# A change to a kernel

A Trainium2 kernel in Tile for eight cores. Each change is traced through the code before it is run; then its result is given, and at the end why.

## The inputs

From the reference program:

~~~python
kernel_name = 'mk_prb_d1_jaxref_r8_989fe9'
_drawn_inputs = setup_float32
def setup_float32(seed: int=0):
    np.random.seed(seed)
    _w = jnp.asarray
    def _L0_attn_setup():
        import jax, jax.numpy as jnp
        import numpy as np
        H = 16
        TOPK_RATIO = 0.05
        LN_EPS = 1e-05
        def _layernorm(t, gamma, beta):
            mu = t.mean(-1, keepdims=True)
            var = t.var(-1, keepdims=True)
            return (t - mu) * jax.lax.rsqrt(var + LN_EPS) * gamma + beta
        key = jax.random.key(0)
        ks = jax.random.split(key, 4)
        B, N, C = (2, 256, 128)
        x = jax.random.normal(ks[0], (B, N, C), dtype=jnp.float32)
        Wqkv = jax.random.normal(ks[1], (3 * C, C), dtype=jnp.float32) * (1.0 / np.sqrt(C))
        Wproj = jax.random.normal(ks[2], (C, C), dtype=jnp.float32) * (1.0 / np.sqrt(C))
        return {'x': x, 'Wqkv': Wqkv, 'bqkv': jnp.zeros((3 * C,), jnp.float32), 'q_gamma': jnp.ones((C // H,), jnp.float32), 'q_beta': jnp.zeros((C // H,), jnp.float32), 'k_gamma': jnp.ones((C // H,), jnp.float32), 'k_beta': jnp.zeros((C // H,), jnp.float32), 'alpha': jnp.full((H,), 0.5, jnp.float32), 'Wproj': Wproj, 'bproj': jnp.zeros((C,), jnp.float32)}
    _L0_attn_in = _L0_attn_setup()
    def _L0_ffn_setup():
        import jax, jax.numpy as jnp
        import numpy as np
        NUM_OPS, B, T, D = (8, 8, 64, 128)
        key = jax.random.key(0)
        k1, k2, k3, k4 = jax.random.split(key, 4)
        x = jax.random.normal(k1, (B, T, D), dtype=jnp.float32)
        W = jax.random.normal(k2, (NUM_OPS, D, D), dtype=jnp.float32) * 0.02
        b = jnp.zeros((NUM_OPS, D), dtype=jnp.float32)
        logits = 0.001 * jax.random.normal(k3, (NUM_OPS,), dtype=jnp.float32)
        u = jax.random.uniform(k4, (NUM_OPS,), dtype=jnp.float32, minval=1e-06, maxval=1.0 - 1e-06)
        return {'x': x, 'W': W, 'b': b, 'logits': logits, 'u': u}
    _L0_ffn_in = _L0_ffn_setup()
    _d = {'L0_attn_x': _L0_attn_in['x'], 'L0_attn_Wqkv': _L0_attn_in['Wqkv'], 'L0_attn_bqkv': _L0_attn_in['bqkv'], 'L0_attn_q_gamma': _L0_attn_in['q_gamma'], 'L0_attn_q_beta': _L0_attn_in['q_beta'], 'L0_attn_k_gamma': _L0_attn_in['k_gamma'], 'L0_attn_k_beta': _L0_attn_in['k_beta'], 'L0_attn_alpha': _L0_attn_in['alpha'], 'L0_attn_Wproj': _L0_attn_in['Wproj'], 'L0_attn_bproj': _L0_attn_in['bproj'], 'L0_ffn_W': _L0_ffn_in['W'], 'L0_ffn_b': _L0_ffn_in['b'], 'L0_ffn_logits': _L0_ffn_in['logits'], 'L0_ffn_u': _L0_ffn_in['u']}
    _x0 = _d['L0_attn_x']
    _d['L0_attn_x'] = jax.random.normal(jax.random.fold_in(jax.random.key(0), 1), (32, 256, 128), dtype=_x0.dtype)
    del _x0
    return _d
def setup_float32(seed=0):
    import zlib
    import numpy as np
    out = dict(_drawn_inputs(seed))
    spreads = {'L0_attn_bqkv': (0.0, 0.1),
     'L0_attn_q_gamma': (1.0, 0.2),
     'L0_attn_q_beta': (0.0, 0.1),
     'L0_attn_k_gamma': (1.0, 0.2),
     'L0_attn_k_beta': (0.0, 0.8),
     'L0_attn_alpha': (0.5, 0.6),
     'L0_attn_bproj': (0.0, 0.1),
     'L0_ffn_b': (0.0, 0.1)}
    factors = {}
    for name, (base, spread) in spreads.items():
        noise = np.random.default_rng([zlib.crc32(name.encode()), seed]).standard_normal(out[name].shape)
        drawn = base * np.exp(spread * noise) if base else spread * noise
        out[name] = jnp.asarray(drawn.astype(out[name].dtype))
    for name, factor in factors.items():
        out[name] = (out[name] * factor).astype(out[name].dtype)
    return out
def setup_inputs():
    return {k: jnp.asarray(v).astype(jnp.bfloat16) for k, v in setup_float32(0).items()}
~~~

## The kernel

This version passes the check below. Parts that the changes do not touch are left out, as marked.

~~~python
import itertools
import numpy as np
import ml_dtypes
import concourse.bass as bass
from concourse import mybir
F32, F16, BF16, F32R, U16 = mybir.dt.float32, mybir.dt.float16, mybir.dt.bfloat16, mybir.dt.float32r, mybir.dt.uint16
ALU = mybir.AluOpType
AF = mybir.ActivationFunctionType
AX = mybir.AxisListType
NB = 4
SCALE = 1.0 / float(np.sqrt(8.0))
EPS = 1e-5
def input_shard_spec():
    return {"L0_attn_x": (("core_a", "core_b", "hbm"), None, None)}
def kernel(tc, ins, outs):
    nc = tc.nc
    V, A, G, T, S = nc.vector, nc.scalar, nc.gpsimd, nc.tensor, nc.sync
    x, out = ins["L0_attn_x"], outs[0]
    blk = (np.arange(128)[:, None] // 8 == np.arange(128)[None, :] // 8).astype(np.float32)
    eye = np.eye(128, dtype=np.float32)
    sel = np.zeros((128, 4, 128), np.float32)
    for g in range(4):
        for j in range(4):
            for d in range(8):
                sel[32 * g + 8 * j + d, j, 32 * g + d] = 1.0
    selq = sel.copy()
    for g in range(4):
        selq[:, :, 32 * g + 16:32 * g + 24] = sel[:, :, 32 * g:32 * g + 8]
    one_rows = np.zeros((128, 1), np.float32)
    for g in range(4):
        one_rows[32 * g + 8:32 * g + 11] = 1.0
    c16 = nc.inline_tensor(np.concatenate([eye, eye - blk / 8, blk], 1).astype(np.float16), name="c16")
    cs16 = nc.inline_tensor(np.stack([sel, selq], 1).reshape(128, 1024).astype(np.float16), name="cs16")
    c32 = nc.inline_tensor(np.concatenate([one_rows, np.tile(np.arange(8, dtype=np.float32), (128, 1))], 1), name="c32")
    pad = np.zeros((128, 2, 4, 32), np.float32)
    for j in range(4):
        for a, val in enumerate((1.0, 1e-8)):
            pad[:, a, j, 8 * j:8 * j + 8] = val
    cbf = nc.inline_tensor(pad.reshape(128, 256).astype(ml_dtypes.bfloat16), name="cbf")
    with (
        tc.sbuf_pool(name="const", bufs=1) as cp,
        tc.sbuf_pool(name="batch", bufs=2) as bp,
        tc.sbuf_pool(name="work", bufs=4) as wp,
        tc.psum_pool(name="ps", bufs=1) as pp,
        tc.tile_pool(name="dram", bufs=1, space=bass.MemoryType.DRAM) as dp,
    ):
        xts = [cp.tile([128, 2, 128], BF16, name=f"xt{b}") for b in range(NB)]
        S.dma_start(out=xts[0][:], in_=x[0].rearrange("(p t) c -> p t c", t=2))
        wq = cp.tile([128, 3, 128], BF16, name="wq")
        A.dma_start(out=wq[:], in_=ins["L0_attn_Wqkv"].rearrange("(s o) c -> o s c", s=3))
        k16 = cp.tile([128, 3, 128], F16, name="k16")
        S.dma_start(out=k16[:], in_=c16[:, :].rearrange("p (a b) -> p a b", a=3))
        ident, cmat, bmask = k16[:, 0, :], k16[:, 1, :], k16[:, 2, :]
        A.preload_act_table_set("natural_log_exp_and_others")
        rw = cp.tile([1, 640], BF16, name="rw")
        off, o = {}, 0
        for nm in ("L0_attn_bqkv", "L0_attn_q_gamma", "L0_attn_k_gamma", "L0_attn_q_beta", "L0_attn_k_beta",
                   "L0_attn_alpha", "L0_attn_bproj", "L0_ffn_logits", "L0_ffn_u"):
            n = ins[nm].shape[0]
            off[nm] = (o, n)
            o += n
        def row(nm, lo=0, n=None):
            a, m = off[nm]
            return rw[0:1, a + lo:a + lo + (m if n is None else n)]
        def load_row(eng, nm):
            eng.dma_start(out=row(nm), in_=ins[nm][:].unsqueeze(0))
        load_row(S, "L0_attn_bqkv")
        bavg = cp.tile([128, 128], F32R, name="bavg")
        kc32 = cp.tile([128, 9], F32, name="kc32")
        for nm in ("L0_attn_k_gamma", "L0_attn_k_beta", "L0_attn_q_gamma", "L0_attn_q_beta"):
            load_row(S, nm)
        S.dma_start(out=kc32[:], in_=c32[:, :])
        onerow, iota = kc32[:, 0:1], kc32[:, 1:9]
        ksel = cp.tile([128, 2, 4, 128], F16, name="ksel")
        S.dma_start(out=ksel[:], in_=cs16[:, :].rearrange("p (a j c) -> p a j c", a=2, j=4))
        S.dma_start(out=xts[1][:], in_=x[1].rearrange("(p t) c -> p t c", t=2))
        wp_ = cp.tile([128, 128], BF16, name="wp_")
        S.dma_start(out=wp_[:], in_=ins["L0_attn_Wproj"][:, :])
        load_row(S, "L0_attn_alpha")
        onesp = cp.tile([128, 2, 4, 32], BF16, name="onesp")
        S.dma_start(out=onesp[:], in_=cbf[:, :].rearrange("p (a j c) -> p a j c", a=2, j=4))
        for nm in ("L0_ffn_logits", "L0_ffn_u", "L0_attn_bproj"):
            load_row(S, nm)
        wb = cp.tile([128, 8, 128], BF16, name="wb")
        S.dma_start(out=wb[:], in_=ins["L0_ffn_W"].rearrange("n d e -> d n e"))
        fb = cp.tile([8, 128], BF16, name="fb")
        S.dma_start(out=fb[:], in_=ins["L0_ffn_b"][:, :])
        for b in range(2, NB):
            S.dma_start(out=xts[b][:], in_=x[b].rearrange("(p t) c -> p t c", t=2))
        epst = cp.tile([128, 1], F32, name="epst")
        V.memset(epst[:], EPS)
        onec = cp.tile([128, 1], F32, name="onec")
        V.memset(onec[:], 1.0)
        ones = cp.tile([1, 256], BF16, name="ones")
        V.memset(ones[:], 1.0)
        KP = cp.tile([128, 4, 256], F16, name="KP")
        QP = [cp.tile([128, 4, 256], F16, name=f"QP{b}") for b in range(2)]
        QTM = [cp.tile([128, 2, 4, 4, 32], F16, name=f"QTM{b}") for b in range(2)]
        VP = [cp.tile([128, 2, 16, 32], BF16, name=f"VP{b}") for b in range(2)]
        VS = [cp.tile([128, 2, 132], BF16, name=f"VS{b}") for b in range(2)]
        KE = [[cp.tile([128, 4, 256], F16, name=f"KE{b}{g}") for g in range(4)] for b in range(2)]
        KT = [[cp.tile([128, 4, 256], F16, name=f"KT{b}{g}") for g in range(4)] for b in range(2)]
        KD = [[cp.tile([128, 4, 128], F16, name=f"KD{b}{g}") for g in range(4)] for b in range(2)]
        KN = cp.tile([128, 4, 128], F16, name="KN")
        B8 = [cp.tile([128, 2, 4, 9], F32, name=f"B8{b}") for b in range(3)]
        for t_ in B8:
            V.memset(t_[:], 3.0e38)
        idr = cp.tile([128, 2, 128], F32R, name="idr")
        def zero(t_):
            G.memset(t_[:].rearrange("p j n -> p (j n)").bitcast(F32), 0.0)
        def zero_set(b):
            G.memset(QTM[b][:], 0.0)
            G.memset(VP[b][:], 0.0)
            G.memset(VS[b][:], 1.0)
# ... lines 115 to 127 left out
        wqk = cp.tile([128, 256], F16, name="wqk")
        bqk = cp.tile([128, 2], BF16, name="bqk")
        bqc = cp.tile([128, 2], F32, name="bqc")
        bqr = cp.tile([1, 256], F16, name="bqr")
        wv = cp.tile([128, 128], BF16, name="wv")
        gb = cp.tile([128, 4], F32, name="gb")
        pw = pp.tile([128, 512], F32, name="pw", tag="st", bufs=4)
        pc = pp.tile([128, 16], F32, name="pc", tag="st", bufs=4)
        pb = pp.tile([1, 256], F32, name="pb", tag="sc", bufs=3)
        def first_consts():
            T.matmul(pw[:, 0:128], lhsT=wq[:, 0, :], rhs=cmat, start=True, stop=True)
            T.matmul(pw[:, 128:256], lhsT=wq[:, 1, :], rhs=cmat, start=True, stop=True)
            T.matmul(pw[:, 256:384], lhsT=wq[:, 2, :], rhs=ident, start=True, stop=True)
            for i in range(2):
                T.matmul(pc[:, i:i + 1], lhsT=row("L0_attn_bqkv", 128 * i, 128), rhs=ones[0:1, 0:1], start=True, stop=True)
            A.copy(out=wqk[:], in_=pw[:, 0:256])
            A.copy(out=bqk[:], in_=pc[:, 0:2])
            A.activation(bavg[:], bmask, AF.Copy, scale=0.125)
        def more_consts():
            T.matmul(pc[:, 8:10], lhsT=cmat, rhs=bqk[:], start=True, stop=True)
            A.copy(out=bqc[:], in_=pc[:, 8:10])
            rx = cp.tile([1, 4, 16, 8], BF16, name="rx")
            V.tensor_copy(rx[:], row("L0_attn_q_gamma", 0, 32).rearrange("p (i d) -> p i d", i=4).unsqueeze(2).to_broadcast([1, 4, 16, 8]))
            for i in range(4):
                T.matmul(pc[:, 2 + i:3 + i], lhsT=rx[0:1, i].rearrange("p a d -> p (a d)"), rhs=ones[0:1, 0:1], start=True, stop=True)
            V.tensor_copy(gb[:], pc[:, 2:6])
        def more_consts2():
            for i, c in enumerate((1.0, -1.0)):
                A.activation(idr[:, i, :], ident, AF.Copy, scale=c)
            A.copy(out=wv[:], in_=pw[:, 256:384])
            for i in range(2):
                T.matmul(pb[:, 128 * i:128 * i + 128], lhsT=bqk[:, i:i + 1], rhs=cmat, start=True, stop=True)
            A.copy(out=bqr[:], in_=pb[:])
        late = {}
        def late_consts():
            pw2 = pp.tile([128, 512], F32, name="ms", tag="st", bufs=4)
            T.matmul(pw2[:, 0:128], lhsT=wp_[:], rhs=ident, start=True, stop=True)
            wpt = cp.tile([128, 128], BF16, name="wpt")
            A.copy(out=wpt[:], in_=pw2[:, 0:128])
            al = cp.tile([128, 6], F32, name="al")
            ax = cp.tile([1, 16, 8], BF16, name="ax")
            G.tensor_copy(ax[:], row("L0_attn_alpha").unsqueeze(2).to_broadcast([1, 16, 8]))
            yield 3
            pa = pp.tile([128, 32], F32, name="pa", tag="st", bufs=4)
            T.matmul(pa[:, 0:1], lhsT=ax[:].rearrange("p a d -> p (a d)"), rhs=ones[0:1, 0:1], start=True, stop=True)
            T.matmul(pa[:, 8:16], lhsT=ones[:, 0:128], rhs=row("L0_ffn_logits"), start=True, stop=True)
            T.matmul(pa[:, 16:24], lhsT=ones[:, 0:128], rhs=row("L0_ffn_u"), start=True, stop=True)
            lu = cp.tile([128, 2, 8], F32, name="lu")
            A.copy(out=lu[:].rearrange("p a b -> p (a b)"), in_=pa[:, 8:24])
            alb = cp.tile([128, 1], F32, name="alb")
            A.copy(out=alb[:], in_=pa[:, 0:1])
            yield 2
            A.activation(al[:, 0:1], alb[:], AF.Abs)
            A.activation(al[:, 2:3], alb[:], AF.Sign)
            A.activation(al[:, 1:2], al[:, 0:1], AF.Exp, scale=-1.0)
            lnu = cp.tile([128, 8], F32, name="lnu")
            A.activation(lnu[:], lu[:, 1, :], AF.Ln)
            lm = cp.tile([128, 8], F32, name="lm")
            V.max(out=lm[:], in_=lu[:, 0, :])
            yield 2
            G.tensor_scalar(al[:, 1:2], al[:, 1:2], 1.0, 0.0, op0=ALU.mult, op1=ALU.add)
            A.activation(al[:, 3:4], al[:, 1:2], AF.Ln, bias=onec[:])
            A.activation(al[:, 3:4], al[:, 3:4], AF.Exp, scale=-1.0)
            el = cp.tile([128, 8], F32, name="el")
            A.activation(el[:], lu[:, 0, :], AF.Exp, bias=lm[:, 0:1], scale=-1.0)
            yield 2
            G.tensor_scalar(al[:, 3:4], al[:, 3:4], -0.5, al[:, 2:3], op0=ALU.add, op1=ALU.mult)
            G.tensor_scalar(al[:, 4:5], al[:, 3:4], 1.0, 0.5, op0=ALU.mult, op1=ALU.add)
            G.tensor_scalar(al[:, 5:6], al[:, 3:4], -1.0, 0.5, op0=ALU.mult, op1=ALU.add)
            late.update(wpt=wpt, a=al[:, 4:5], na=al[:, 5:6])
            sc = cp.tile([128, 8], F32, name="sc")
            G.tensor_tensor(sc[:], el[:], lnu[:], op=ALU.mult)
            yield 3
            sm = cp.tile([128, 8], F32, name="sm")
            V.max(out=sm[:], in_=sc[:])
            si = cp.tile([128, 8], mybir.dt.uint32, name="si")
            V.max_index(out=si[:], in_max=sm[:], in_values=sc[:])
            yield
            sif = cp.tile([128, 1], F32, name="sif")
            V.tensor_copy(sif[:], si[:, 0:1])
            yield
            oh = cp.tile([128, 8], F32, name="oh")
            V.tensor_scalar(oh[:], iota, sif[:], None, op0=ALU.is_equal)
            oh16 = cp.tile([128, 8], F16, name="oh16")
            V.tensor_scalar(oh16[:], iota, sif[:], None, op0=ALU.is_equal)
            yield
            po = pp.tile([8, 128], F16, name="po", tag="st", bufs=4)
            T.transpose(po[:], oh16[:], ident)
            ohT = cp.tile([8, 128], BF16, name="ohT")
            A.copy(out=ohT[:], in_=po[:])
            wsel = cp.tile([128, 128], F32, name="wsel")
            wtmp = cp.tile([128, 128], F32, name="wtmp")
            G.tensor_scalar(wsel[:], wb[:, 0, :], oh[:, 0:1], 1.0, op0=ALU.mult, op1=ALU.mult)
            for i in range(1, 8):
                if i % 2:
                    yield
                G.tensor_scalar(wtmp[:], wb[:, i, :], oh[:, i:i + 1], 1.0, op0=ALU.mult, op1=ALU.mult)
                G.tensor_tensor(wsel[:], wsel[:], wtmp[:], op=ALU.add)
            wf = cp.tile([128, 128], BF16, name="wf")
            G.tensor_copy(wf[:], wsel[:])
            late.update(wf=wf, ohT=ohT)
        st = {}
        every = [cp.tile([128, 8, 256], BF16, name=f"every{b}") for b in range(NB)]
        def prologue(b):
            s = st[b] = {}
            xt = xts[b]
            E0 = b == 0
            W = 1 if E0 else 2
            W1 = 1 if b == NB - 1 else 2
            W3 = 2 if b == NB - 1 else 3
            bs = bp.tile([128, 2, 6], F32, name="bs")
            mv = bp.tile([128, 2, 2], F32, name="mv")
# ... lines 240 to 244 left out
            rs = bp.tile([128, 2], F32, name="rs")
            A.activation(rs[:], mv[:, :, 1], AF.Ln, bias=epst[:])
            A.activation(rs[:], rs[:], AF.Exp, scale=-0.5)
            yield W
            nm = bp.tile([128, 2], F32, name="nm")
            V.scalar_tensor_tensor(nm[:], mv[:, :, 0], -1.0, rs[:], op0=ALU.mult, op1=ALU.mult)
            xn = bp.tile([128, 2, 128], F16, name="xn")
            for t in range(2):
                (V if E0 else G).tensor_scalar(xn[:, t, :], xt[:, t, :], rs[:, t:t + 1], nm[:, t:t + 1], op0=ALU.mult, op1=ALU.add)
            yield W if b < 2 else 3
            pt = pp.tile([128, 2, 128], F16, name="pt", tag="st", bufs=4)
            xnT = s["xnT"] = bp.tile([128, 256], F16, name="xnT", bufs=4)
# ... lines 257 to 260 left out
            pq = pp.tile([128, 2, 256], F32, name="pq", tag="st", bufs=4)
            sq = bp.tile([128, 2, 256], F32R, name="sq", bufs=1)
            rq = bp.tile([128, 2, 256], F32, name="rq", bufs=1)
            qn = bp.tile([128, 2, 256], F32, name="qn", bufs=1)
            q3 = bp.tile([128, 640], F16, name="q3")
            qk = q3[:, 0:512].rearrange("p (i n) -> p i n", i=2)
            def affine(eng, i):
                eng.tensor_scalar(qk[:, i, :], qn[:, i, :], gb[:, i:i + 1], gb[:, 2 + i:3 + i], op0=ALU.mult, op1=ALU.add)
            if E0:
# ... lines 270 to 274 left out
                pv = pp.tile([128, 2, 256], F32, name="pv", tag="st", bufs=4)
                for i in (1, 0):
                    T.matmul(pv[:, i, :], lhsT=bavg[:], rhs=sq[:, i, :], start=True, stop=True)
                for i in (1, 0):
                    A.activation(rq[:, i, :], pv[:, i, :], AF.Ln, bias=epst[:])
                    A.activation(rq[:, i, :], rq[:, i, :], AF.Exp, scale=-0.5)
                yield W
                for i in (1, 0):
                    V.scalar_tensor_tensor(qn[:, i, :], pq[:, i, :], bqc[:, i:i + 1], rq[:, i, :], op0=ALU.add, op1=ALU.mult)
                    affine(V, i)
                yield W
            else:
                qc = bp.tile([128, 2, 256], F32, name="qc", bufs=1)
                for i in (1, 0):
                    T.matmul(pq[:, i, :], lhsT=wqk[:, 128 * i:128 * i + 128], rhs=xnT[:], start=True, stop=False)
                    T.matmul(pq[:, i, :], lhsT=bqr[:, 128 * i:128 * i + 128], rhs=ones[:], start=False, stop=True)
                A.activation(sq[:], pq[:], AF.Square)
                A.copy(out=qc[:], in_=pq[:])
                yield W
                pv = pp.tile([128, 2, 256], F32, name="pv", tag="st", bufs=4)
                for i in (1, 0):
                    T.matmul(pv[:, i, :], lhsT=bavg[:], rhs=sq[:, i, :], start=True, stop=True)
                A.activation(rq[:], pv[:], AF.Ln, bias=epst[:])
                A.activation(rq[:], rq[:], AF.Exp, scale=-0.5)
                yield W
                for i in (1, 0):
                    G.tensor_tensor(qn[:, i, :], qc[:, i, :], rq[:, i, :], op=ALU.mult)
                    affine(G, i)
                    if i:
                        G.tensor_scalar(q3[:, 512:640], q3[:, 256:384], -1.0, 1.0, op0=ALU.mult, op1=ALU.mult)
                yield W
            def pad_out(i, j0, n, eng=A):
                pz = pp.tile([128, 2, 256], F32, name="pz", tag="st", bufs=4)
                for k in range(n):
                    T.matmul(pz[:, k, :], lhsT=ksel[:, 1 - i, j0 + k, :], rhs=qk[:, i, :], start=True, stop=True)
                dst = (KP if i else QP[0])[:, j0:j0 + n, :]
                if i:
                    A.activation(dst, pz[:, 0:n, :], AF.Identity, bias=onerow)
                elif eng is V:
                    V.tensor_copy(dst, pz[:, 0:n, :])
                else:
                    A.copy(out=dst, in_=pz[:, 0:n, :])
            def negate(eng, j0, n):
                eng.tensor_scalar(KN[:, j0:j0 + n, :], KP[:, j0:j0 + n, 0:128], -1.0, 1.0, op0=ALU.mult, op1=ALU.mult)
            def spread(first):
                if first:
                    for g in range(4):
                        lo = 32 * g
                        S.dma_start(out=KD[0][g][lo:lo + 8], in_=KP[lo:lo + 8, :, 128:256])
                        S.dma_start(out=KD[0][g][lo + 16:lo + 24], in_=KN[lo:lo + 8])
                for g in range(4):
                    lo = 32 * g
                    rows = 9 if first else 11
                    S.dma_start(out=(KE if first else KT)[0][g][lo:lo + rows], in_=KP[lo:lo + rows])
            if E0:
# ... lines 330 to 341 left out
                pad_out(0, 2, 2)
                spread(False)
            else:
                D = dp.tile([128, 640], F16, name=f"D{b}")
                S.dma_start(out=D[:], in_=q3[:])
                def fill(dst, g, lo, c0, c1):
                    S.dma_start(out=dst[32 * g + lo:32 * g + lo + 8],
                                in_=D[32 * g:32 * g + 32, c0:c1].rearrange("(j d) n -> d j n", j=4))
# ... lines 350 to 361 left out
            ptk = pp.tile([128, 2, 2, 128], F16, name="ptk", tag="st", bufs=4)
            for t in range(2):
                for i in range(2):
                    T.transpose(ptk[:, t, i, :], qk[:, i, 128 * t:128 * t + 128], ident)
            tks = bp.tile([128, 2, 2, 128], F16, name="tks")
            A.copy(out=tks[:], in_=ptk[:])
            yield W3
            qtm = QTM[b % 2]
            for t in range(2):
                G.tensor_copy(qtm[:, t, :, :, 0:8].rearrange("p j g d -> p g j d"),
                              tks[:, t, 0, :].rearrange("p (g j d) -> p g j d", g=4, j=4))
            mx = bp.tile([128, 64], F16, name="mx")
            tk = tks[:].rearrange("p t i (h d) -> p (t i h) d", d=8)
            V.tensor_reduce(mx[:], tk, axis=AX.X, op=ALU.max)
            ls = bp.tile([128, 64, 8], F16, name="ls", bufs=1)
            yield W1
            G.tensor_tensor(ls[:], tk, mx[:].unsqueeze(2).to_broadcast([128, 64, 8]), op=ALU.subtract)
            pvv = pp.tile([128, 2, 128], F32, name="pvv", tag="st", bufs=4)
            for t in range(2):
                T.matmul(pvv[:, t, :], lhsT=xnT[:, 128 * t:128 * t + 128], rhs=wv[:], start=True, stop=False)
                T.matmul(pvv[:, t, :], lhsT=ones[:, 0:128], rhs=row("L0_attn_bqkv", 256, 128), start=False, stop=True)
            vs, vp = VS[b % 2], VP[b % 2]
            A.copy(out=vs[:, :, 0:128], in_=pvv[:])
            yield W3
            ex = bp.tile([128, 2, 2, 128], F16, name="ex")
            A.activation(ex[:], ls[:].rearrange("p (t i h) d -> p t i (h d)", t=2, i=2), AF.Exp)
            yield W3
            for t in range(2):
                a = vp[:, t]
                dst = bass.AP(a.tensor, a.offset, [list(a.ap[0]), [128, 4], [40, 4], [1, 8]])
                G.tensor_copy(dst, vs[:, t, 0:128].rearrange("p (g j d) -> p g j d", g=4, j=4))
            sk = bp.tile([128, 2, 16], F32, name="sk")
            V.tensor_reduce(sk[:], ex[:, :, 1, :].rearrange("p t (h d) -> p t h d", d=8), axis=AX.X, op=ALU.add)
            pe = pp.tile([128, 2, 128], F16, name="pe", tag="st", bufs=4)
            for t in range(2):
                T.transpose(pe[:, t, :], ex[:, t, 0, :], ident)
            eqT = bp.tile([128, 256], F16, name="eqT")
            A.copy(out=eqT[:], in_=pe[:])
            yield W1
            A.activation(sk[:], sk[:], AF.Ln)
            A.activation(sk[:], sk[:], AF.Exp, scale=-1.0)
            yield W1
            kf = bp.tile([128, 2, 16, 8], F16, name="kf")
            for t in range(2):
                G.tensor_tensor(kf[:, t], ex[:, t, 1, :].rearrange("p (h d) -> p h d", d=8),
                                sk[:, t, :].unsqueeze(2).to_broadcast([128, 16, 8]), op=ALU.mult)
            yield W3
            pkv = pp.tile([128, 132], F32, name="pkv", tag="st", bufs=4)
            for t in range(2):
                T.matmul(pkv[:, 0:129], lhsT=kf[:, t].rearrange("p h d -> p (h d)"), rhs=vs[:, t, 0:129], start=(t == 0), stop=(t == 1))
            kvs = bp.tile([128, 132], F32, name="kvs")
            A.copy(out=kvs[:, 0:129], in_=pkv[:, 0:129])
            yield W1
            kvb = bp.tile([128, 128], BF16, name="kvb")
            ks = bp.tile([128, 1], F32, name="ks")
            ksb = bp.tile([128, 128], F16, name="ksb")
# ... lines 418 to 423 left out
            pl = pp.tile([128, 2, 256], F32, name="pl", tag="st", bufs=4)
            T.matmul(pl[:, 0, :], lhsT=kvb[:], rhs=eqT[:], start=True, stop=True)
            T.matmul(pl[:, 1, :], lhsT=ksb[:], rhs=eqT[:], start=True, stop=True)
            rl = bp.tile([128, 256], F32, name="rl", bufs=1)
            A.activation(rl[:], pl[:, 1, :], AF.Ln)
            A.activation(rl[:], rl[:], AF.Exp, scale=-1.0)
            pls = bp.tile([128, 256], F32, name="pls", bufs=1)
            A.activation(pls[:], pl[:, 0, :], AF.Copy, scale=late["na"])
            yield 2
            ol = s["ol"] = bp.tile([128, 256], F32, name="ol", bufs=3)
            G.tensor_tensor(ol[:], pls[:], rl[:], op=ALU.mult)
        U = {}
        NU = 4 * NB
        NH = 4 * NU
        def diff(n, cnt=2):
# ... lines 439 to 442 left out
            pd = pp.tile([128, 2, 2, 128], F32, name="dd", tag="st", bufs=4)
# ... lines 444 to 454 left out
            r = wp.tile([128, cnt, 2, 128], F32R, name=f"r{cnt}", bufs=4)
# ... lines 456 to 458 left out
        def scores(n):
# ... lines 460 to 462 left out
            if g == 0:
                U[u] = dict(m8=wp.tile([128, 2, 4, 16], F32, name="m8"), es={})
            ps = U[u]["ps", g] = pp.tile([128, 2, 256], F32, name="sc", tag="sc", bufs=3)
# ... lines 466 to 474 left out
        def topk(n, other=()):
            u, g = divmod(n, 4)
            ps, m8, b8 = U[u].pop(("ps", g)), U[u]["m8"], B8[u % 3]
            other = iter(other)
            full = n < 2
            w = 256 if full else 128
            s2 = wp.tile([128, 2, w], F32, name=f"s2{w}", bufs=2 if full else 4)
            if full:
                V.memset(b8[:, :, g, 1:9], -3.0e38)
            for t in range(2):
                V.max(out=m8[:, t, g, 0:8], in_=ps[:, t, 0:w])
                next(other, None)
            for t in range(2):
                V.match_replace(out=s2[:, t, :], in_to_replace=m8[:, t, g, 0:8], in_values=ps[:, t, 0:w], imm_value=-3.0e38)
                next(other, None)
            for t in range(2 if not full else 0):
                V.max(out=b8[:, t, g, 1:9], in_=ps[:, t, 128:256])
                next(other, None)
            for t in range(2):
                V.max(out=m8[:, t, g, 8:16], in_=s2[:, t, :])
                next(other, None)
            for _ in other:
                pass
        def early_v(u, g0=0, g1=4):
            b, j = divmod(u, 4)
            v1, q8 = U[u]["m8"][:, :, g0:g1, 0], QTM[b % 2][:, :, j, g0:g1, 8]
            pm = [wp.tile([128, 2, g1 - g0], F32, name=f"pm{k}") for k in range(2)]
            V.tensor_scalar(q8, v1, -1.0, None, op0=ALU.mult)
            yield
            for k, c in enumerate((4e-6, -4e-6)):
                V.scalar_tensor_tensor(pm[k][:], v1, c, q8, op0=ALU.mult, op1=ALU.subtract)
            yield
            c0 = U[u]["c0", g0] = wp.tile([128, 2, g1 - g0], F32, name="c0")
            V.tensor_tensor(c0[:], pm[0][:], pm[1][:], op=ALU.max)
        def stats(u, g0=0, g1=4):
            b, j = divmod(u, 4)
            n = g1 - g0
            m8, b8, qtm = U[u]["m8"][:], B8[u % 3][:], QTM[b % 2]
            q8, q9, q10 = (qtm[:, :, j, g0:g1, r] for r in (8, 9, 10))
            mn = wp.tile([128, 2, n, 2, 7], F32, name="mn")
            if n == 4:
                av = bass.AP(m8.tensor, m8.offset + 11, [list(m8.ap[0]), [16, 8], [1, 2], [-1, 7]])
                bv = bass.AP(b8.tensor, b8.offset, [list(b8.ap[0]), [9, 8], [0, 2], [1, 7]])
                V.tensor_tensor(mn[:].rearrange("p t g c i -> p (t g) c i"), av, bv, op=ALU.min)
                yield
            for t in range(2 if n < 4 else 0):
                av = bass.AP(m8.tensor, m8.offset + 64 * t + 16 * g0 + 11, [list(m8.ap[0]), [16, n], [1, 2], [-1, 7]])
                bv = bass.AP(b8.tensor, b8.offset + 36 * t + 9 * g0, [list(b8.ap[0]), [9, n], [0, 2], [1, 7]])
                V.tensor_tensor(mn[:, t], av, bv, op=ALU.min)
                yield
            vw = U[u]["vw", g0] = wp.tile([128, 2, n, 2], F32, name="vw")
            V.tensor_reduce(vw[:], mn[:], axis=AX.X, op=ALU.max)
            yield
            sm = U[u]["sm", g0] = wp.tile([128, 2, n], F32, name="sm")
            V.tensor_tensor(sm[:], vw[:, :, :, 0], vw[:, :, :, 1], op=ALU.add)
        def stats2(u, g0=0, g1=4):
            b, j = divmod(u, 4)
            n = g1 - g0
            q8, q9, q10 = (QTM[b % 2][:, :, j, g0:g1, r] for r in (8, 9, 10))
            sm = U[u].pop(("sm", g0))
            c0 = U[u].pop(("c0", g0))
            w = wp.tile([128, 2, n], F32, name="w")
            V.scalar_tensor_tensor(q9, sm[:], -0.5, c0[:], op0=ALU.mult, op1=ALU.add)
            V.scalar_tensor_tensor(w[:], sm[:], -0.5, c0[:], op0=ALU.mult, op1=ALU.add)
            yield
            V.tensor_tensor(q10, w[:], q9, op=ALU.subtract)
        def stats_t(u, g0=0, g1=4):
            b, j = divmod(u, 4)
            qtm = QTM[b % 2]
            lo, hi = 32 * g0, 32 * g1
            pqa = pp.tile([128, 2, 128], F16, name="pqa", tag="st", bufs=4)
            for t in range(2):
                T.transpose(pqa[lo:hi, t, :], qtm[:, t, j, g0:g1].rearrange("p g r -> p (g r)"), ident)
            if g0 == 0:
                U[u]["qa"] = wp.tile([128, 256], F16, name="qa", bufs=3)
            A.copy(out=U[u]["qa"][lo:hi, :], in_=pqa[lo:hi].rearrange("p t n -> p (t n)"))
        def keys(n, rows):
            u, g = divmod(n, 4)
            b, j = divmod(u, 4)
            qa = U[u]["qa"]
            if u == NU - 1:
                return (KE if rows == 9 else KT)[b % 2][g][32 * g:32 * g + rows, j, :], qa[32 * g:32 * g + rows, :]
            return (KE if rows == 9 else KT)[b % 2][g][:, j, :], qa[:]
        def wexp(n):
            u, g = divmod(n, 4)
            kp, qa = keys(n, 9)
            pE = pp.tile([128, 2, 256], F32, name="st", tag="st", bufs=4)
            for mh in range(2):
                T.matmul(pE[:, mh, :], lhsT=kp[:, 128 * mh:128 * mh + 128], rhs=qa, start=True, stop=True)
            e = wp.tile([128, 2, 256], F16, name="e", bufs=16)
            A.activation(e[:], pE[:], AF.Exp, scale=SCALE)
            U[u]["es"][g] = [e]
        def wsel_(n, on_dve, tag="st"):
            u, g = divmod(n, 4)
            kp, qa = keys(n, 11)
            pT = pp.tile([128, 2, 256], F32, name=tag, tag=tag, bufs=4 if tag == "st" else 3)
            for mh in range(2):
                T.matmul(pT[:, mh, :], lhsT=kp[:, 128 * mh:128 * mh + 128], rhs=qa, start=True, stop=True)
            em = wp.tile([128, 2, 256], F16, name="em", bufs=12)
            e = U[u]["es"][g][0]
            if on_dve:
                V.scalar_tensor_tensor(em[:], pT[:], 0.0, e[:], op0=ALU.is_ge, op1=ALU.mult)
            else:
                sg = wp.tile([128, 2, 256], U16, name="sg", bufs=6)
                A.activation(sg[:], pT[:], AF.Sign)
                G.tensor_tensor(em[:].bitcast(U16), e[:].bitcast(U16), sg[:], op=ALU.mult)
            U[u]["es"][g].append(em)
        def av_mm(u, mh, heads=range(4)):
            b, j = divmod(u, 4)
            if "av" not in st[b]:
                st[b]["av"] = pp.tile([128, 2, 256], F32, name="av", tag="av", bufs=1)
            av, es = st[b]["av"], U[u]["es"]
            plan = (("v", 1, 0), (0, 1, 1), (1, 0, 1))
            for k in range(3):
                for g in heads:
                    which, src, slot = plan[k]
                    lhsT = VP[b % 2][:, mh, 4 * g + j, :] if which == "v" else onesp[:, which, j, :]
                    last = j == 3 and mh == 1 and k != 1
                    T.matmul(av[32 * g:32 * g + 32, slot, :], lhsT=lhsT, rhs=es[g][src][:, mh, :],
                             start=(j == 0 and mh == 0 and k == 0), stop=last, skip_group_check=True)
        def epilogue(b, cc):
            s = st[b]
            av = s["av"]
            tail = b == NB - 1
            pf = None
            def proj_pre():
                nonlocal pf
                pf = pp.tile([128, 2, 128], F32, name="pf", tag="st", bufs=4)
                for t in range(2):
                    T.matmul(pf[:, t, :], lhsT=s["xnT"][:, 128 * t:128 * t + 128], rhs=late["wf"][:], start=(t == 0), stop=False, skip_group_check=True)
                    T.matmul(pf[:, t, :], lhsT=ident, rhs=xts[b][:, t, :], start=False, stop=False, skip_group_check=True)
                    T.matmul(pf[:, t, :], lhsT=late["ohT"][:], rhs=fb[:], start=False, stop=False, skip_group_check=True)
                    T.matmul(pf[:, t, :], lhsT=ones[:, 0:128], rhs=row("L0_attn_bproj"), start=False, stop=False, skip_group_check=True)
            if tail:
                proj_pre()
                yield
            rd = bp.tile([128, 256], F32, name="rd", bufs=1)
            A.activation(rd[:], av[:, 1, :], AF.Ln)
            A.activation(rd[:], rd[:], AF.Exp, scale=-1.0)
            if not tail:
                an = bp.tile([128, 256], F32, name="an", bufs=1)
                A.activation(an[:], av[:, 0, :], AF.Copy, scale=late["a"])
            yield
            o1 = bp.tile([128, 256], F32, name="o1", bufs=1)
            oT = bp.tile([128, 256], BF16, name="oT")
            if tail:
                V.scalar_tensor_tensor(o1[:], av[:, 0, :], late["a"], rd[:], op0=ALU.mult, op1=ALU.mult)
                V.tensor_tensor(oT[:], o1[:], s["ol"][:], op=ALU.add)
            else:
                G.tensor_tensor(o1[:], an[:], rd[:], op=ALU.mult)
                G.tensor_tensor(oT[:], o1[:], s["ol"][:], op=ALU.add)
            yield
            yield
            if not tail:
                proj_pre()
            for t in range(2):
                T.matmul(pf[:, t, :], lhsT=oT[:, 128 * t:128 * t + 128], rhs=late["wpt"][:], start=False, stop=True, skip_group_check=True)
            fin = bp.tile([128, 2, 128], BF16, name="fin")
            A.copy(out=fin[:], in_=pf[:])
            cc.remote_dma_broadcast_einops(every[b][:], fin[:].rearrange("p t c -> p (t c)"), remote_sem=cc.sems[b], repeat="R p f -> S p R f")
            cc.wait_inc(cc.sems[b], 16, acquire=[every[b][:]])
            S.dma_start(out=out.rearrange("(r b) (p t) c -> b p r (t c)", b=NB, t=2)[b], in_=every[b][:])
        LU = NU - 1
        e_at, t_at, a_at = {}, {}, {}
        for n in range(4 * LU - 8):
            e_at.setdefault(n + (7 if n < 40 else 6), []).append(n)
            t_at.setdefault(n + (9 if n < 40 else 7), []).append(n)
        for u in range(LU - 3):
            a_at.setdefault(4 * u + (14 if u < 10 else 12), []).append((u, 0))
            a_at.setdefault(4 * u + (15 if u < 10 else 13), []).append((u, 1))
# ... lines 645 to 651 left out
        with (
            tc.manual_schedule(),
            tc.collective(replica_groups=[list(range(8))], shared_outs=[e[:] for e in every], sems=NB) as cc,
        ):
            pro0, pro1 = prologue(0), prologue(1)
# ... lines 657 to 673 left out
            for i in range(NH):
# ... lines 675 to 680 left out
                if i in (28, 44, 58):
                    gens.append([epilogue(i // 16 - 1, cc), i])
                if i == 8:
                    gens.append([late_consts(), i])
                if i % 2 and i + 6 < NH:
                    diff(i + 5)
                for item in list(gens):
                    if item[1] == i:
                        try:
                            step = next(item[0]) or 1
                            item[1] = i + (1 if item[0] is pro1 and i < 4 else step)
                        except StopIteration:
                            gens.remove(item)
                ch = itertools.chain
                if g == 0 and u == LU:
                    topk(i, ch(early_v(u - 1), stats(u - 1), stats2(u - 1)))
                elif g == 0 and u:
                    topk(i, ch(early_v(u - 1), stats(u - 1)))
                elif g == 1 and u and u < LU:
                    topk(i, stats2(u - 1))
                elif u == LU and g == 2:
                    topk(i, ch(early_v(u, 0, 2), stats(u, 0, 2), stats2(u, 0, 2)))
                else:
                    topk(i)
                for n in e_at.get(i, []):
                    wexp(n)
                for n in t_at.get(i, []):
                    wsel_(n, False)
                for a in a_at.get(i, []):
                    av_mm(*a)
                if u == LU:
                    if g == 0:
                        stats_t(u - 1)
                    elif g == 2:
                        stats_t(u, 0, 2)
                elif g == (1 if u > 10 else 2) and u:
                    stats_t(u - 1)
            for gen, _ in gens:
                for _ in gen:
                    pass
            n0 = 4 * LU
            for _ in ch(early_v(LU, 2, 4), stats(LU, 2, 4), stats2(LU, 2, 4)):
                pass
            for n in (n0 - 1, n0, n0 + 1):
                wsel_(n, True, "sc")
            stats_t(LU, 2, 4)
            av_mm(LU - 2, 0)
            for n in (n0 + 2, n0 + 3):
                wexp(n)
            for n in (n0 + 2, n0 + 3):
                wsel_(n, True)
            av_mm(LU - 2, 1)
            epi = epilogue(NB - 1, cc)
            next(epi)
            av_mm(LU - 1, 0)
            av_mm(LU - 1, 1)
            for hs in ((0, 1), (2, 3)):
                for mh in range(2):
                    av_mm(LU, mh, hs)
            for _ in epi:
                pass
~~~

## The check

Each version is built for the chip and then run in the instruction-level simulator with its race detector on. The run must end, and the outputs must be finite and agree with the reference within bounds. A version can fail by a data race, a semaphore race, a deadlock, NaN or inf, wrong values, a read of memory that it has not written, or a refusal by the build. The simulator fills memory that was never written with NaN and refuses most reads of bytes that still belong to an earlier tile. Tile gives a tile its slot at its first write; tiles of one tag take their slots in the order in which the code first writes them, while other ready work may be reordered; a deadlock over slots is found when the kernel is built.

## Change 1, to the kernel above

~~~diff
--- before.py
+++ after.py
@@ -31,7 +31,9 @@
         one_rows[32 * g + 8:32 * g + 11] = 1.0
     c16 = nc.inline_tensor(np.concatenate([eye, eye - blk / 8, blk], 1).astype(np.float16), name="c16")
     cs16 = nc.inline_tensor(np.stack([sel, selq], 1).reshape(128, 1024).astype(np.float16), name="cs16")
-    c32 = nc.inline_tensor(np.concatenate([one_rows, np.tile(np.arange(8, dtype=np.float32), (128, 1))], 1), name="c32")
+    nexp = np.kron(np.eye(32, dtype=np.float32), -np.ones((1, 8), np.float32))
+    cn16 = nc.inline_tensor(np.concatenate([nexp, nexp], 0).astype(np.float16), name="cn16")
+    c32 = nc.inline_tensor(one_rows, name="c32")
     pad = np.zeros((128, 2, 4, 32), np.float32)
     for j in range(4):
         for a, val in enumerate((1.0, 1e-8)):
@@ -55,7 +57,7 @@
         rw = cp.tile([1, 640], BF16, name="rw")
         off, o = {}, 0
         for nm in ("L0_attn_bqkv", "L0_attn_q_gamma", "L0_attn_k_gamma", "L0_attn_q_beta", "L0_attn_k_beta",
-                   "L0_attn_alpha", "L0_attn_bproj", "L0_ffn_logits", "L0_ffn_u"):
+                   "L0_attn_alpha", "L0_ffn_logits", "L0_ffn_u"):
             n = ins[nm].shape[0]
             off[nm] = (o, n)
             o += n
@@ -66,25 +68,25 @@
             eng.dma_start(out=row(nm), in_=ins[nm][:].unsqueeze(0))
         load_row(S, "L0_attn_bqkv")
         bavg = cp.tile([128, 128], F32R, name="bavg")
-        kc32 = cp.tile([128, 9], F32, name="kc32")
+        kc32 = cp.tile([128, 1], F32, name="kc32")
         for nm in ("L0_attn_k_gamma", "L0_attn_k_beta", "L0_attn_q_gamma", "L0_attn_q_beta"):
             load_row(S, nm)
         S.dma_start(out=kc32[:], in_=c32[:, :])
-        onerow, iota = kc32[:, 0:1], kc32[:, 1:9]
+        onerow = kc32[:, 0:1]
         ksel = cp.tile([128, 2, 4, 128], F16, name="ksel")
         S.dma_start(out=ksel[:], in_=cs16[:, :].rearrange("p (a j c) -> p a j c", a=2, j=4))
         S.dma_start(out=xts[1][:], in_=x[1].rearrange("(p t) c -> p t c", t=2))
         wp_ = cp.tile([128, 128], BF16, name="wp_")
         S.dma_start(out=wp_[:], in_=ins["L0_attn_Wproj"][:, :])
+        kexp = cp.tile([64, 256], F16, name="kexp")
+        S.dma_start(out=kexp[:], in_=cn16[:, :])
         load_row(S, "L0_attn_alpha")
         onesp = cp.tile([128, 2, 4, 32], BF16, name="onesp")
         S.dma_start(out=onesp[:], in_=cbf[:, :].rearrange("p (a j c) -> p a j c", a=2, j=4))
-        for nm in ("L0_ffn_logits", "L0_ffn_u", "L0_attn_bproj"):
+        for nm in ("L0_ffn_logits", "L0_ffn_u"):
             load_row(S, nm)
-        wb = cp.tile([128, 8, 128], BF16, name="wb")
-        S.dma_start(out=wb[:], in_=ins["L0_ffn_W"].rearrange("n d e -> d n e"))
-        fb = cp.tile([8, 128], BF16, name="fb")
-        S.dma_start(out=fb[:], in_=ins["L0_ffn_b"][:, :])
+        fb = cp.tile([2, 128], BF16, name="fb")
+        S.dma_start(out=fb[0:1], in_=ins["L0_attn_bproj"][:].unsqueeze(0))
         for b in range(2, NB):
             S.dma_start(out=xts[b][:], in_=x[b].rearrange("(p t) c -> p t c", t=2))
         epst = cp.tile([128, 1], F32, name="epst")
@@ -93,6 +95,8 @@
         V.memset(onec[:], 1.0)
         ones = cp.tile([1, 256], BF16, name="ones")
         V.memset(ones[:], 1.0)
+        ones2 = cp.tile([2, 128], BF16, name="ones2")
+        V.memset(ones2[:], 1.0)
         KP = cp.tile([128, 4, 256], F16, name="KP")
         QP = [cp.tile([128, 4, 256], F16, name=f"QP{b}") for b in range(2)]
         QTM = [cp.tile([128, 2, 4, 4, 32], F16, name=f"QTM{b}") for b in range(2)]
@@ -182,6 +186,7 @@
             A.activation(al[:, 1:2], al[:, 0:1], AF.Exp, scale=-1.0)
             lnu = cp.tile([128, 8], F32, name="lnu")
             A.activation(lnu[:], lu[:, 1, :], AF.Ln)
+            yield 2
             lm = cp.tile([128, 8], F32, name="lm")
             V.max(out=lm[:], in_=lu[:, 0, :])
             yield 2
@@ -197,35 +202,17 @@
             late.update(wpt=wpt, a=al[:, 4:5], na=al[:, 5:6])
             sc = cp.tile([128, 8], F32, name="sc")
             G.tensor_tensor(sc[:], el[:], lnu[:], op=ALU.mult)
-            yield 3
+            yield 4
             sm = cp.tile([128, 8], F32, name="sm")
             V.max(out=sm[:], in_=sc[:])
             si = cp.tile([128, 8], mybir.dt.uint32, name="si")
             V.max_index(out=si[:], in_max=sm[:], in_values=sc[:])
             yield
-            sif = cp.tile([128, 1], F32, name="sif")
-            V.tensor_copy(sif[:], si[:, 0:1])
-            yield
-            oh = cp.tile([128, 8], F32, name="oh")
-            V.tensor_scalar(oh[:], iota, sif[:], None, op0=ALU.is_equal)
-            oh16 = cp.tile([128, 8], F16, name="oh16")
-            V.tensor_scalar(oh16[:], iota, sif[:], None, op0=ALU.is_equal)
-            yield
-            po = pp.tile([8, 128], F16, name="po", tag="st", bufs=4)
-            T.transpose(po[:], oh16[:], ident)
-            ohT = cp.tile([8, 128], BF16, name="ohT")
-            A.copy(out=ohT[:], in_=po[:])
-            wsel = cp.tile([128, 128], F32, name="wsel")
-            wtmp = cp.tile([128, 128], F32, name="wtmp")
-            G.tensor_scalar(wsel[:], wb[:, 0, :], oh[:, 0:1], 1.0, op0=ALU.mult, op1=ALU.mult)
-            for i in range(1, 8):
-                if i % 2:
-                    yield
-                G.tensor_scalar(wtmp[:], wb[:, i, :], oh[:, i:i + 1], 1.0, op0=ALU.mult, op1=ALU.mult)
-                G.tensor_tensor(wsel[:], wsel[:], wtmp[:], op=ALU.add)
+            idx = S.value_load(si[0:1, 0:1], min_val=0, max_val=7)
             wf = cp.tile([128, 128], BF16, name="wf")
-            G.tensor_copy(wf[:], wsel[:])
-            late.update(wf=wf, ohT=ohT)
+            S.dma_start(out=wf[:], in_=ins["L0_ffn_W"][bass.ds(idx, 1)].rearrange("o d e -> d (o e)"))
+            S.dma_start(out=fb[1:2], in_=ins["L0_ffn_b"][bass.ds(idx, 1), :])
+            late.update(wf=wf)
         st = {}
         every = [cp.tile([128, 8, 256], BF16, name=f"every{b}") for b in range(NB)]
         def prologue(b):
@@ -302,7 +289,8 @@
                     affine(G, i)
                     if i:
                         G.tensor_scalar(q3[:, 512:640], q3[:, 256:384], -1.0, 1.0, op0=ALU.mult, op1=ALU.mult)
-                yield W
+                    yield 1
+                yield W - 1
             def pad_out(i, j0, n, eng=A):
                 pz = pp.tile([128, 2, 256], F32, name="pz", tag="st", bufs=4)
                 for k in range(n):
@@ -363,28 +351,31 @@
             for t in range(2):
                 for i in range(2):
                     T.transpose(ptk[:, t, i, :], qk[:, i, 128 * t:128 * t + 128], ident)
-            tks = bp.tile([128, 2, 2, 128], F16, name="tks")
-            A.copy(out=tks[:], in_=ptk[:])
-            yield W3
             qtm = QTM[b % 2]
             for t in range(2):
-                G.tensor_copy(qtm[:, t, :, :, 0:8].rearrange("p j g d -> p g j d"),
-                              tks[:, t, 0, :].rearrange("p (g j d) -> p g j d", g=4, j=4))
+                A.copy(out=qtm[:, t, :, :, 0:8].rearrange("p j g d -> p g j d"),
+                       in_=ptk[:, t, 0, :].rearrange("p (g j d) -> p g j d", g=4, j=4))
             mx = bp.tile([128, 64], F16, name="mx")
-            tk = tks[:].rearrange("p t i (h d) -> p (t i h) d", d=8)
-            V.tensor_reduce(mx[:], tk, axis=AX.X, op=ALU.max)
-            ls = bp.tile([128, 64, 8], F16, name="ls", bufs=1)
+            V.tensor_reduce(mx[:], ptk[:].rearrange("p t i (h d) -> p (t i h) d", d=8), axis=AX.X, op=ALU.max)
             yield W1
-            G.tensor_tensor(ls[:], tk, mx[:].unsqueeze(2).to_broadcast([128, 64, 8]), op=ALU.subtract)
+            pmx = pp.tile([64, 128], F16, name="pmx", tag="st", bufs=4)
+            T.transpose(pmx[:], mx[:], ident)
+            mxT = bp.tile([64, 128], F16, name="mxT")
+            A.copy(out=mxT[:], in_=pmx[:])
             pvv = pp.tile([128, 2, 128], F32, name="pvv", tag="st", bufs=4)
             for t in range(2):
                 T.matmul(pvv[:, t, :], lhsT=xnT[:, 128 * t:128 * t + 128], rhs=wv[:], start=True, stop=False)
                 T.matmul(pvv[:, t, :], lhsT=ones[:, 0:128], rhs=row("L0_attn_bqkv", 256, 128), start=False, stop=True)
             vs, vp = VS[b % 2], VP[b % 2]
             A.copy(out=vs[:, :, 0:128], in_=pvv[:])
-            yield W3
+            yield 2
+            pls = pp.tile([128, 2, 2, 128], F32, name="pls", tag="st", bufs=4)
+            for t in range(2):
+                T.matmul(pls[:, t].rearrange("p i c -> p (i c)"), lhsT=mxT[32 * t:32 * t + 32, :], rhs=kexp[32 * t:32 * t + 32, :], start=True, stop=False, skip_group_check=True)
+                for i in range(2):
+                    T.matmul(pls[:, t, i, :], lhsT=qk[:, i, 128 * t:128 * t + 128], rhs=ident, start=False, stop=True, skip_group_check=True)
             ex = bp.tile([128, 2, 2, 128], F16, name="ex")
-            A.activation(ex[:], ls[:].rearrange("p (t i h) d -> p t i (h d)", t=2, i=2), AF.Exp)
+            A.activation(ex[:], pls[:], AF.Exp)
             yield W3
             for t in range(2):
                 a = vp[:, t]
@@ -594,7 +585,6 @@
                              start=(j == 0 and mh == 0 and k == 0), stop=last, skip_group_check=True)
         def epilogue(b, cc):
             s = st[b]
-            av = s["av"]
             tail = b == NB - 1
             pf = None
             def proj_pre():
@@ -603,11 +593,14 @@
                 for t in range(2):
                     T.matmul(pf[:, t, :], lhsT=s["xnT"][:, 128 * t:128 * t + 128], rhs=late["wf"][:], start=(t == 0), stop=False, skip_group_check=True)
                     T.matmul(pf[:, t, :], lhsT=ident, rhs=xts[b][:, t, :], start=False, stop=False, skip_group_check=True)
-                    T.matmul(pf[:, t, :], lhsT=late["ohT"][:], rhs=fb[:], start=False, stop=False, skip_group_check=True)
-                    T.matmul(pf[:, t, :], lhsT=ones[:, 0:128], rhs=row("L0_attn_bproj"), start=False, stop=False, skip_group_check=True)
+                    T.matmul(pf[:, t, :], lhsT=ones2[:], rhs=fb[:], start=False, stop=tail, skip_group_check=True)
             if tail:
                 proj_pre()
+                pre = bp.tile([128, 2, 128], F32, name="pre", bufs=1)
+                A.copy(out=pre[:], in_=pf[:])
                 yield
+                pf = pp.tile([128, 2, 128], F32, name="pf", tag="st", bufs=4)
+            av = s["av"]
             rd = bp.tile([128, 256], F32, name="rd", bufs=1)
             A.activation(rd[:], av[:, 1, :], AF.Ln)
             A.activation(rd[:], rd[:], AF.Exp, scale=-1.0)
@@ -628,9 +621,12 @@
             if not tail:
                 proj_pre()
             for t in range(2):
-                T.matmul(pf[:, t, :], lhsT=oT[:, 128 * t:128 * t + 128], rhs=late["wpt"][:], start=False, stop=True, skip_group_check=True)
+                T.matmul(pf[:, t, :], lhsT=oT[:, 128 * t:128 * t + 128], rhs=late["wpt"][:], start=tail and t == 0, stop=True, skip_group_check=True)
             fin = bp.tile([128, 2, 128], BF16, name="fin")
-            A.copy(out=fin[:], in_=pf[:])
+            if tail:
+                V.tensor_tensor(fin[:], pf[:], pre[:], op=ALU.add)
+            else:
+                A.copy(out=fin[:], in_=pf[:])
             cc.remote_dma_broadcast_einops(every[b][:], fin[:].rearrange("p t c -> p (t c)"), remote_sem=cc.sems[b], repeat="R p f -> S p R f")
             cc.wait_inc(cc.sems[b], 16, acquire=[every[b][:]])
             S.dma_start(out=out.rearrange("(r b) (p t) c -> b p r (t c)", b=NB, t=2)[b], in_=every[b][:])
@@ -702,6 +698,9 @@
                     topk(i, ch(early_v(u, 0, 2), stats(u, 0, 2), stats2(u, 0, 2)))
                 else:
                     topk(i)
+                if i == 52:
+                    epi = epilogue(NB - 1, cc)
+                    next(epi)
                 for n in e_at.get(i, []):
                     wexp(n)
                 for n in t_at.get(i, []):
@@ -730,12 +729,9 @@
             for n in (n0 + 2, n0 + 3):
                 wsel_(n, True)
             av_mm(LU - 2, 1)
-            epi = epilogue(NB - 1, cc)
-            next(epi)
             av_mm(LU - 1, 0)
             av_mm(LU - 1, 1)
-            for hs in ((0, 1), (2, 3)):
-                for mh in range(2):
-                    av_mm(LU, mh, hs)
+            av_mm(LU, 0)
+            av_mm(LU, 1)
             for _ in epi:
                 pass
~~~

### Trace

1. The diff, in order.
- `nexp` and `cn16` [64,256] f16 are added; `c32` and `kc32` shrink to one column; `iota` goes.
- `L0_attn_bproj` leaves `rw`. `wb` goes. `fb` becomes [2,128] with row 0 from bproj. `kexp` and `ones2` are added.
- `late_consts`: one yield is added and one lengthened. The one-hot and G sum become `S.value_load` and two S DMAs at `bass.ds(idx, 1)`.
- `prologue`: extra yields after each `affine`. `tks` and `ls` go. `qtm` and `mx` read `ptk` (tag st), and `pmx` and a PSUM `pls` join tag st.
- `epilogue`: `av` is read later, the tail sums `pf` and `pre`, and its first step moves to i == 52.
- The last `av_mm` calls take all heads.

2. Constants and rows. `rw` now uses 384 + 4·8 + 16 + 8 + 8 = 448 of 640 columns. The order q_gamma, k_gamma, q_beta, k_beta is kept, so `row("L0_attn_q_gamma", 0, 32)` still spans all four. No printed line still uses `iota`, `oh`, `ohT`, `wb` or `row("L0_attn_bproj")`. SBUF shrinks: `wb` alone was 2 KiB per partition and `kexp` takes 512 bytes.

3. Does the max subtraction index correctly? `mx` has columns (t i h), so after `T.transpose(pmx[:], mx[:], ident)` partition 32t + 16i + h holds one maximum per token. Row r = 16i + h of `nexp` has -1 in columns 8r to 8r+7, which is 128i + 8h + d. `kexp` repeats this at partitions 0-31 and 32-63. For t = 1, `mxT[32:64]` and `kexp[32:64]` start alike, at a legal row position. Then `lhsT=qk[:, i, 128t:...]` with `rhs=ident` adds the transposed qk. The sum is qk minus its maximum, in fp32. The maxima are f16 copies of f16 values, so exact. Correct.

4. Written bits in `pls`. It is 2·2·128·4 = 2048 bytes, one bank. At t = 0 the start clears the bank, writes columns 0-255, and two matmuls add in 0-127 and 128-255. At t = 1 the start clears all bits again but keeps the data, writes 256-511, and two add there. No t = 0 matmul follows the second clear, so by the Trainium skill's page on PSUM nothing is lost.

5. Do row tiles collide in that bank? The PSUM page warns of two TensorE writes from different row tiles of one mode, which Tile does not separate. The K=32 matmul at rows 0-31 and the one at rows 32-63 have two K=128 matmuls between them, using every row group. The two small tiles are therefore not adjacent, and each neighbour shares its row group. TensorE matmuls start and complete in program order. No collision follows.

6. Operands on `ptk`. ScalarE and VectorE may read f16 PSUM; GpSimd no longer touches this data. The reduce takes a maximum, so no low-precision sum arises. Both readers share a bank, and Tile serialises different engines there. `pmx` is f16 like its input. Legal.

7. Slots of tag st. `pmx`, `pvv` and `pls` are each written and read within one segment. `ptk` is now released inside its own segment. st 4 + sc 3 + av 1 = 8 banks. The tail's first `pf` is drained by `A.copy(out=pre[:], in_=pf[:])` at once, and the second `pf` takes its slot at the final matmuls. None of the new tiles is held over later allocations, so no slot cycle appears.

8. Do earlier writes of `qtm` and `vp` overwrite batch b-2 before its reads? From `ptk`, VP used to come 3+2+3+3 = 11 steps later for b = 2 and now comes 2+2+3 = 7. The last read of VP for batch 0 is u = 3, mh = 1 at i = 27. The fills of b = 2 are in left-out lines before `ptk`. The old KT of batch 0 is last read by `wsel_(15)` at i = 24, so a passing fill of it lies at i = 25 or later. Then `ptk` is at 25 or later, VP at 32 or later. For b = 3, `wsel_(31)` is at 40, so `ptk` is at 41 or later and VP at 41+1+2+2 = 46, after i = 43. QTM's last old `stats_t` is at i = 18 and 34, earlier still. The fills' exact place is not printed, but the margin is wide.

9. Is `late["na"]` set before `pls` in prologue 0? The segments of `late_consts` run at i = 8, 11, 13, 15, 17, 19, 23, 24. `late.update(... na ...)` moves from 17 to 19. From `ptk` at step p, the `pl` segment moves from p + 20 to p + 2+2+3+2+2+3+2 = p + 16, plus any yield in lines 418-423. It must come after 19. QTM formerly had to be ready by `stats_t(0)` at i = 6, which bounds p by 3 from above. The lower bound sits in left-out lines 657-673. With a yield in 418-423 and p near 3 the order holds; this stays a residual risk and would be a missing key at build.

10. The selected expert. `si` comes from `V.max_index` at i = 23, and `idx` is loaded on S at 24 and used only by S DMAs, so the register belongs to the issuing engine. Every partition holds the same scores, so partition 0 suffices. `ins["L0_ffn_W"][bass.ds(idx, 1)]` is [1,128,128], rearranged to [128, 128] with d on partitions, as the old `wb[:, i, :]` was. The merged `o` has size one. `late["wf"]` exists at 24. Epilogue 0 starts at 28 and calls `proj_pre` later; Tile holds its matmul on both DMAs. `fb` row 0 is written at the start and row 1 at 24, so both rows exist before K = 2 is read. S waits on V for `si`, and no printed V work before it waits on a later S DMA.

11. Tail. At i == 52 `st[3]["xnT"]`, `late["wf"]` and `fb` are all written earlier. The first `pf` starts at t = 0 only; t = 1 finds clear bits and overwrites. The second `pf` uses `start=tail and t == 0` the same way. `V.tensor_tensor(fin[:], pf[:], pre[:])` has one PSUM input. `av = s["av"]` runs after the resume, when batch 3's `av_mm` has made it. Non-tail calls keep stop on the last matmul. `epi` is not in `gens`, so it is resumed only at the end.

12. Last `av_mm`. Both calls cover heads 0-3 for each mh; start is only at j = 0, so regrouping changes nothing. The additional prologue yields let `qc` and `qn` live one step longer.

13. Weighing. No certain fault was found. The riskiest new access is the K=32 accumulation in `pls`, closed by `start=True` once per t with its adds immediately following. Left over are the order of `late["na"]` and the builder's treatment of the dynamic slice. The forecast is a pass.

Verdict before the run: it passes the check (chance of passing: 80 in 100).

### Result

The version failed with a data race.

~~~text
concourse.bass_interp.WorkerRaceCondition: Worker process crashed during simulation: 1 (exit code 1), 2 (exit code 1), 3 (exit code 1), 4 (exit code 1), 5 (exit code 1), 6 (exit code 1), 7 (exit code 1), 8 (exit code 1)
Worker 1 raised bass_rust.PsumBankConflict: PSUM bank conflict (core 0): PE WRITE(pls_611) and the earlier PE WRITE(pls_611) both use PSUM bank 0, partitions 0-31, and nothing orders them: the earlier instruction is PE instruction #216 and engine PE is only synchronized with PE instructions through #182. PSUM collision: two Tensor Engine matmuls from different row tiles (stationary operands at SBUF partitions 0 and 32, tiling mode 32x128) write the same PSUM bank quadrant (partitions 0-127 and 0-127) without ordering. The PE array runs different row tiles of one tiling mode concurrently; on tr [cut]
Prior Instruction I-612 :  PE Matmult out=[dt.float32@pls_611_set:[[512, 128], [1, 256]]] in=[dt.float16@kexp_132_set:[[256, 32], [1, 256]], dt.float16@mxT_550_set:[[128, 32], [1, 128]]] start_tensor_calc=True stop_tensor_calc=False tile_size=(32, 128) tile_position=(0, 0) ldweights=False  layer=timed_kernel
Current Instruction I-615 :  PE Matmult out=[dt.float32@pls_611_set+256:[[512, 128], [1, 256]]] in=[dt.float16@kexp_132_set+8192:[[256, 32], [1, 256]], dt.float16@mxT_550_set+4096:[[128, 32], [1, 128]]] start_tensor_calc=True stop_tensor_calc=False tile_size=(32, 128) tile_position=(32, 0) ldweights=False  layer=timed_kernel
Prior Instruction Traceback:
File "kernel.py", line 686, in kernel
step = next(item[0]) or 1
File "kernel.py", line 374, in prologue
T.matmul(pls[:, t].rearrange("p i c -> p (i c)"), lhsT=mxT[32 * t:32 * t + 32, :], rhs=kexp[32 * t:32 * t + 32, :], start=True, stop=False, skip_group_check=True)
~~~

## Trying a fix

The message sets I-615 against I-612, both PE writes of `pls_611` in bank 0. I-612 is the t = 0 matmul on `mxT[0:32]` and `kexp[0:32]`, tile position (0, 0); I-615 is the t = 1 matmul on `mxT[32:64]` and `kexp[32:64]`, tile position (32, 0). Both have tile size (32, 128). The earlier is PE instruction #216, while PE is synchronized only through #182; the sentence on the chip is cut. Two K=128 matmuls stand between them, but queue order is no completion wait, so step 5's conclusion fails. The line that slices `mxT` by `32 * t` set it off. A repair must use one row tile for both halves, or separate banks. A block-diagonal `kexp` contracted over all 64 rows does so without another PSUM slot. No other printed group mixes row tiles in one tile.

~~~diff
--- before.py
+++ after.py
@@ -33,5 +33,5 @@
     cs16 = nc.inline_tensor(np.stack([sel, selq], 1).reshape(128, 1024).astype(np.float16), name="cs16")
     nexp = np.kron(np.eye(32, dtype=np.float32), -np.ones((1, 8), np.float32))
-    cn16 = nc.inline_tensor(np.concatenate([nexp, nexp], 0).astype(np.float16), name="cn16")
+    cn16 = nc.inline_tensor(np.kron(np.eye(2, dtype=np.float32), nexp).astype(np.float16), name="cn16")
     c32 = nc.inline_tensor(one_rows, name="c32")
     pad = np.zeros((128, 2, 4, 32), np.float32)
@@ -79,5 +79,5 @@
         wp_ = cp.tile([128, 128], BF16, name="wp_")
         S.dma_start(out=wp_[:], in_=ins["L0_attn_Wproj"][:, :])
-        kexp = cp.tile([64, 256], F16, name="kexp")
+        kexp = cp.tile([64, 512], F16, name="kexp")
         S.dma_start(out=kexp[:], in_=cn16[:, :])
         load_row(S, "L0_attn_alpha")
@@ -372,5 +372,5 @@
             pls = pp.tile([128, 2, 2, 128], F32, name="pls", tag="st", bufs=4)
             for t in range(2):
-                T.matmul(pls[:, t].rearrange("p i c -> p (i c)"), lhsT=mxT[32 * t:32 * t + 32, :], rhs=kexp[32 * t:32 * t + 32, :], start=True, stop=False, skip_group_check=True)
+                T.matmul(pls[:, t].rearrange("p i c -> p (i c)"), lhsT=mxT[:], rhs=kexp[:, 256 * t:256 * t + 256], start=True, stop=False, skip_group_check=True)
                 for i in range(2):
                     T.matmul(pls[:, t, i, :], lhsT=qk[:, i, 128 * t:128 * t + 128], rhs=ident, start=False, stop=True, skip_group_check=True)
~~~

Both K=64 matmuls now start at partition 0, so they share one row tile. Rows outside half t meet zeros, so the sums stay the same for finite maxima. `cn16` and `kexp` are both [64, 512]; `kexp` grows by 512 bytes per partition, less than the removed `wb` freed. The build finished, so `late["na"]` was present. What remains is a later fault that the early stop hid, around the dynamic DMA or the tail. Chance of passing: 86 in 100.

The patched version was refused by the build.

~~~text
(TensorTensor: I-735)Source Kernel "test_kernel:timed_kernel"File "kernel.py",line 571 [ERROR] [NCC_EBIR039] Integer operation mult with dtype uint16 not supported on Pool engine - This operation/dtype combination is not supported on Pool engine. Bitwise ops (and, or, xor, not) are only supported on DVE for 32-bit integers. abs_value_int is a unary op and not valid for TensorTensor.
~~~

### A second try, on top of the first

The conflict on `pls_611` is not reported again, but the build refuses this version, so the run does not confirm the first patch. I-735 at line 571 is `G.tensor_tensor(em[:].bitcast(U16), e[:].bitcast(U16), sg[:], op=ALU.mult)` in `wsel_`: counting back from the change's hunk at line 585 gives it. NCC_EBIR039 rejects a uint16 `mult` on Pool. Neither change 1 nor the first patch touches that line, and the kernel above, which passes, holds it too; the message does not explain this. A repair must multiply in a float type and still turn a sign of -1 into 0. `Sign` into F16, then `Relu`, gives exactly 0 or 1; the F16 product keeps the work on `G` and still drops a tie at 0. No other printed Pool instruction multiplies integers.

~~~diff
--- before.py
+++ after.py
@@ -567,7 +567,8 @@
                 V.scalar_tensor_tensor(em[:], pT[:], 0.0, e[:], op0=ALU.is_ge, op1=ALU.mult)
             else:
-                sg = wp.tile([128, 2, 256], U16, name="sg", bufs=6)
+                sg = wp.tile([128, 2, 256], F16, name="sg", bufs=6)
                 A.activation(sg[:], pT[:], AF.Sign)
-                G.tensor_tensor(em[:].bitcast(U16), e[:].bitcast(U16), sg[:], op=ALU.mult)
+                A.activation(sg[:], sg[:], AF.Relu)
+                G.tensor_tensor(em[:], e[:], sg[:], op=ALU.mult)
             U[u]["es"][g].append(em)
         def av_mm(u, mh, heads=range(4)):
~~~

No printed Pool multiply has an integer type now. `sg` keeps its size and six buffers, and `e` holds exponentials with the row maximum subtracted, so they are finite and 0 or 1 times them is exact in F16. By the Trainium skill's page on ScalarE, relu is in every table set, so `Relu` needs no other set. The risk is another refusal that this one hid, or a race that the build stopped short of showing, in the dynamic DMA or the tail. Chance of passing: 77 in 100.

The patched version passed the check.

The run confirms both patches together, and nothing was run on a chip. Contracting over 64 rows from partition 0 removes the second row tile and gives up no printed overlap; the F16 product removes the integer multiply on `G`, at the price of one more ScalarE instruction per call of that branch. No run tested that hunk without the first. Both tries named their repairs too strictly: an explicit wait between the two row tiles would also order them, and the `on_dve` branch shows that the product can be made on `V` instead.

## Why change 1 failed

The rule that decides the race is on the Trainium skill's PSUM page and in the message: different row tiles must not write one bank × quadrant at the same time, and software must keep them apart. Disjoint columns do not help. Before the change the maxima were subtracted by `G.tensor_tensor(ls[:], tk, ...)` in SBUF, so no matmul took part.

The refusal by the build has its own rule, given in its message: `mult` on uint16 is not supported on Pool, so on that engine the product cannot stay in uint16. The line is also in the kernel above, which passed, and no printed message explains the difference.

For a chip the row-tile case is unclear. The skill measured the collision for different row tiles, but here two K=128 matmuls on every row group stand between, and it also says matmuls start and complete in program order. Whether these two can overlap is not run.

The trace in hindsight. Step 5 went wrong. It quoted the right warning, then closed it with "The two small tiles are therefore not adjacent" and with program order of matmuls. It assumed that intervening full-array matmuls count as synchronization. The PSUM page puts the duty on software, and program order on PE was exactly what the message did not accept. Step 13 then named this very accumulation as the riskiest access and closed it with `start=True`, which concerns the written bits and orders nothing.

Step 3's "at a legal row position" is true, but legality of the position says nothing about the shared bank. Step 9 left the order of `late["na"]` open; a missing key would have stopped the kernel while its code was traced, and the failing version reached the simulator. Step 4's account of the written bits agrees with the skill. Step 13's other doubt, the dynamic slice, drew no refusal, and the patched version keeps it. The trace did not look at the uint16 product in `wsel_`, which the change leaves alone.

To carry over. When matmuls whose operands lie in different row tiles of one tiling mode write the same PSUM bank × quadrant, move their outputs apart (a bank for each row tile is the simple way), put an explicit wait between them, or make all of them use one row tile; the detector does not count other TensorE matmuls in between as ordering.
